# A change to a kernel

A Trainium2 kernel in raw Bass. Each change is traced through the code before it is run; then its result is given, and at the end why.

## The inputs

The reference program's inputs, by name, type and shape:

~~~text
x: float32 [64, 128, 256]
ctx_1024: float32 [64, 128, 256]
mask_BxSxS2_ff1: float32 [64, 128, 128]
g_xattn: float32 [1]
g_ffn: float32 [1]
L0_xattn_Wq: float32 [256, 256]
L0_xattn_bq: float32 [256]
L0_xattn_Wk: float32 [256, 256]
L0_xattn_bk: float32 [256]
L0_xattn_Wv: float32 [256, 256]
L0_xattn_bv: float32 [256]
L0_xattn_Wo: float32 [256, 256]
L0_xattn_bo: float32 [256]
L0_ffn_gate_w: float32 [8, 256]
L0_ffn_w_gate: float32 [8, 1024, 256]
L0_ffn_w_up: float32 [8, 1024, 256]
L0_ffn_w_down: float32 [8, 256, 1024]
~~~

## The kernel

This version passes the check below. Parts that the changes do not touch are left out, as marked.

~~~python
from contextlib import ExitStack
import concourse.bass as bass
from concourse import mybir
F32 = mybir.dt.float32
F32R = mybir.dt.float32r
F16 = mybir.dt.float16
BF16 = mybir.dt.bfloat16
ALU = mybir.AluOpType
ACT = mybir.ActivationFunctionType
AXX = mybir.AxisListType.X
B, S, D = 64, 128, 256
H, DH = 16, 16
E, FF, K = 8, 1024, 32
P = 128
DC = D // P
FC = FF // P
GB = 4
G = B // GB
T = GB * S
HU = 4
UB = H // HU
U = GB * UB
HC = P // DH
VP = 3 * DH
# ... lines 25 to 30 left out
class Chain:
    def __init__(self, eng, sem, base=0):
        self.eng, self.sem, self.base, self.n = eng, sem, base, 0
    def mark(self, ins):
        self.n += 1
        ins.then_inc(self.sem, 1)
    def settle(self):
        self.eng.wait_ge(self.sem, self.base + self.n)
    def link(self, ins):
        self.mark(ins)
        self.settle()
class Room:
    def __init__(self, nc, ctx, tag):
        self.nc, self.ctx, self.tag = nc, ctx, tag
    def sb(self, name, shape, dt):
        return self.ctx.enter_context(self.nc.sbuf_tensor(f"{self.tag}_{name}", shape, dt))
    def ps(self, name, shape, dt):
        return self.ctx.enter_context(self.nc.psum_tensor(f"{self.tag}_{name}", shape, dt))
    def sem(self, name):
        return self.ctx.enter_context(self.nc.semaphore(f"{self.tag}_{name}"))
def raw(ap):
    return ap.bitcast(F32)
def constants(nc, keep, a):
    c = {
        "id32": keep.sb("id32", [P, P], F32),
        "id16": keep.sb("id16", [P, P], F16),
# ... lines 57 to 63 left out
    with ExitStack() as ctx:
# ... lines 65 to 69 left out
        def _(sp):
# ... lines 71 to 73 left out
        def _(act):
# ... lines 75 to 77 left out
        def _(pool):
            chain = Chain(pool, pool_link)
# ... lines 80 to 85 left out
            for name in ("id32", "id16", "idb"):
                chain.mark(nc.gpsimd.affine_select(out=c[name][:], in_=c[name][:], compare_op=ALU.not_equal, fill=1.0,
                                                   base=0, pattern=[[-1, P]], channel_multiplier=1))
            for half in range(DC):
                v = c["own"][:, half, :, :]
                for sign, base in ((1, K * EC * half), (-1, K - 1 - K * EC * half)):
                    chain.link(nc.gpsimd.affine_select(out=v, in_=v, compare_op=ALU.is_ge, fill=0.0, base=base,
# ... lines 93 to 99 stand in the diff
        WN = ("q", "k", "v", "o")
        wraw = r.sb("wraw", [P, DC, D], F32)
        whi = {n: r.sb(f"w{n}hi", [P, DC, D], F32R) for n in WN}
        wlo = {n: r.sb(f"w{n}lo", [P, DC, D], F32R) for n in WN}
        gateT = r.sb("gateT", [P, DC, E], F32)
        bqk = r.sb("bqk", [P, 2, DC], F32)
        bvo = r.sb("bvo", [P, 2, D], F32)
        minus_half = r.sb("minus_half", [P, GB], F32)
        after = r.sb("after", [P, 4], F32)
        eps = r.sb("eps", [P, GB], F32)
        x_in = r.sb("x_in", [P, GB, D], F32)
        x_res = r.sb("x_res", [P, GB, D], F32)
# ... lines 112 to 118 stand in the diff
        rstd = r.sb("rstd", [P, 2, GB], F32)
        xn = r.sb("xn", [P, GB, D], F32)
        xnhi = r.sb("xnhi", [P, DC, T], F32R)
        xnlo = r.sb("xnlo", [P, DC, T], F32R)
        qhi = r.sb("qhi", [P, 2, DC, T], F32R)
        qlo = r.sb("qlo", [P, 2, DC, T], F32R)
        kk = r.sb("kk", [P, 2, DC, T], F32R)
        kb = [r.sb(f"kb{i}", [P, 2, DC, HC, 2 * S], F32R) for i in range(2)]
        v32 = r.sb("v32", [P, 2, D], F32)
        vr = r.sb("vr", [P, 2, D], F32)
# ... lines 129 to 137 stand in the diff
        on = r.sb("on", [P, 2, GB, D], F32)
# ... lines 139 to 145 stand in the diff
        lsum = r.sb("lsum", [P, GB], F32)
        score_ps = [r.ps(f"score{i}", [P, HU, S], F32) for i in range(2)]
        pT_ps = [r.ps(f"pT_ps{i}", [P, 2, HU, S], F16) for i in range(2)]
        o_ps = [r.ps(f"o_ps{i}", [P, 512], F32) for i in range(2)]
        m_ps = [r.ps(f"m_ps{i}", [P, 512], F32) for i in range(2)]
        w_loaded, w_split, w_link = r.sem("w_loaded"), r.sem("w_split"), r.sem("w_link")
        w_hi = r.sem("w_hi")
        const_loaded, bias_ready = r.sem("const_loaded"), r.sem("bias_ready")
# ... lines 154 to 166 stand in the diff
        pT_out = [r.sem("pT_out_even"), r.sem("pT_out_odd")]
        o_read, on_ready = r.sem("o_read"), r.sem("on_ready")
        oT_full, ohi_ready, o_split = r.sem("oT_full"), r.sem("ohi_ready"), r.sem("o_split")
        wo_full, x2_ready, stats2_ready, rstd2_ready, xln_ready = (
            r.sem(n) for n in ("wo_full", "x2_ready", "stats2_ready", "rstd2_ready", "xln_ready"))
        xres_biased = r.sem("xres_biased")
        xlnT_full, xlnT_out, lg_full, lg_out, lgx_ready, aff_ready = (
            r.sem(n) for n in ("xlnT_full", "xlnT_out", "lg_full", "lg_out", "lgx_ready", "aff_ready"))
        x2_stored, xln_stored = r.sem("x2_stored"), r.sem("xln_stored")
        x_v = a["x"].rearrange("(g b) p d -> g p b d", b=GB)
        y_v = a["ctxT"].rearrange("(c p) (g t) -> g p c t", p=P, t=T)
        mask_v = a["mask"].rearrange("(g b) q k -> g q b k", b=GB)
# ... lines 179 to 195 stand in the diff
            for n, name in enumerate(WN):
                if n:
                    sp.wait_ge(w_split, n)
                sp.dma_start(wraw[:], a[f"w{name}T"].rearrange("(c p) n -> p c n", p=P)).then_inc(w_loaded, 16)
            sp.dma_start(gateT[:], a["gateT"].rearrange("(c p) n -> p c n", p=P)).then_inc(const_loaded, 16)
            with nc.allow_non_contiguous_dma(reason="bias columns, once"):
                sp.dma_start(bqk[:, 0, :], a["bq"].rearrange("(c p) -> p c", p=P)).then_inc(const_loaded, 16)
# ... lines 203 to 235 stand in the diff
            sp.wait_ge(xln_stored, 16 * G)
        @block.gpsimd
        def _(pool):
# ... lines 239 to 242 left out
            pool.wait_ge(rstd_link, 1)
            pool.wait_ge(bias_ready, 1)
            def rsqrt(n, ready, done, base):
# ... lines 246 to 273 stand in the diff
            pe.wait_ge(w_split, 4)
            pe.wait_ge(const_loaded, 80)
            def three(out, whi_, wlo_, xhi_, xlo_, first, last):
# ... lines 277 to 285 stand in the diff
                    pair, t = b // 2, slice((b % 2) * S, (b % 2 + 1) * S)
                    u = (g - 1) * U + s
                    if s == 0:
                        pe.wait_ge(q_split, g * 2)
                    if s % (U // 2) == 0:
                        pe.wait_ge(k_spread[pair], g * 16 * 2 * HC)
                    if not isinstance(g, int) or g > 1 or s >= 2:
                        pe.wait_ge(negs_ready, u - 1)
                    q1 = qhi[:, old, ch, b * S:(b + 1) * S]
                    q2 = qlo[:, old, ch, b * S:(b + 1) * S]
# ... lines 296 to 339 stand in the diff
                                                           on[:, par, b, ch * P:(ch + 1) * P], c["id32"][:])
                            last.then_inc(oT_full, 1)
                    if has_c and C_WO <= s < C_WO + GB:
                        b = s - C_WO
                        if b == 0:
                            pe.wait_ge(o_split, (g - 1) * 2)
                        t = slice(b * S, (b + 1) * S)
# ... lines 347 to 349 left out
                        if b % 2:
                            last.then_inc(wo_full, 1)
                    if has_c and s == C_LNT:
                        pe.wait_ge(xln_ready, g - 1)
# ... lines 354 to 358 left out
                    if has_c and s == C_LG:
                        pe.wait_ge(xlnT_out, (g - 1) * 2)
                        for b in range(GB):
                            for ch in range(DC):
                                last = nc.tensor.matmul(m_ps[0][:, b * E:(b + 1) * E], xlnT[:, ch, b * S:(b + 1) * S],
                                                        gateT[:, ch, :], start=(ch == 0), stop=(ch == DC - 1))
# ... lines 365 to 375 stand in the diff
                                                           xn[:, b, ch * P:(ch + 1) * P], c["id32"][:])
                            last.then_inc(xnT_full, 1)
                    if has_a and s in (A_Q, A_K):
                        name, hi, lo, full = ("q", xnhi, xnlo, q_full) if s == A_Q else ("k", yhi, ylo, k_full)
                        if s == A_Q:
                            pe.wait_ge(xn_split, (g + 1) * 2)
                        else:
                            pe.wait_ge(y_split, (g + 1) * 2)
                            pe.wait_ge(yhi_ready, g + 1)
# ... lines 385 to 391 left out
                    if has_a and A_V <= s < A_V + GB:
                        b = s - A_V
                        if b == 0:
                            pe.wait_ge(k_split, (g + 1) * 2)
# ... lines 396 to 399 left out
                        if b % 2:
                            last.then_inc(v_full, 1)
            steps(pe, step)
        @block.scalar
        def _(act):
            for n, name in enumerate(WN):
# ... lines 406 to 444 stand in the diff
                        nc.scalar.activation(lgx[:], lg[:], ACT.Exp).then_inc(lg_out, 1)
# ... lines 446 to 459 stand in the diff
                        for ch in range(DC):
                            act.wait_ge(k_full, g * 2 + ch + 1)
                            if not isinstance(g, int) or g > 0:
                                for pair in range(2):
# ... lines 464 to 469 stand in the diff
            for n, name in enumerate(WN):
                dve.wait_ge(w_hi, n + 1)
                nc.vector.scalar_tensor_tensor(out=wlo[name][:], in0=wraw[:], scalar=-0.25 if name == "q" else 1.0,
                                               in1=whi[name][:], op0=ALU.mult, op1=ALU.subtract).then_inc(w_split, 1)
            dve.wait_ge(const_loaded, 80)
            nc.vector.tensor_scalar(bvo[:, 1, :], bvo[:, 1, :], c["tg"][:, 0:1], None, ALU.mult).then_inc(w_link, 1)
            nc.vector.tensor_scalar(bqk[:, 0, :], bqk[:, 0, :], -0.25, None, ALU.mult).then_inc(w_link, 1)
            dve.wait_ge(w_link, 2)
            nc.vector.tensor_copy(after[:, 0:2], bqk[:, 0, :]).then_inc(bias_ready, 1)
            def norm(x_tile, out, n, chain, ready, rstd_done, count, done):
                for b in range(GB):
                    chain.mark(nc.vector.bn_stats(stats[:, n, b, :], x_tile[:, b, :]))
                chain.settle()
                nc.vector.tensor_copy(after[:, 2 + n:3 + n], stats[:, n, 0, 0:1])
                for b in range(GB):
                    last = nc.vector.bn_aggr(mv[:, n, b, :], stats[:, n, b, :])
                last.then_inc(ready, 1)
            def normalise(x_tile, out, n, rstd_done, count, done):
                dve.wait_ge(rstd_done, count)
                for b in range(GB):
# ... lines 490 to 517 stand in the diff
                            last = nc.vector.tensor_tensor_reduce(
# ... lines 519 to 552 stand in the diff
                            nc.vector.tensor_tensor(olo[:, ch, :], m_ps[ch][:], ohi[:, ch, :], ALU.subtract).then_inc(o_split, 1)
                    if has_c and s in (C_WO + 1, C_WO + 3):
                        n = (s - C_WO) // 2
# ... lines 556 to 562 stand in the diff
                            in1=x_res[:, 2 * n:2 * n + 2, :], op0=ALU.mult, op1=ALU.add).then_inc(x2_ready, 1)
                    if has_c and s == C_WO + 3:
                        dve.wait_ge(x2_ready, (g - 1) * 2)
                        norm(x2, xln, 1, Chain(dve, ln2_link, (g - 2) * GB), stats2_ready, None, None, None)
                    if has_c and s == C_WO + 4:
                        if not isinstance(g, int) or g > 2:
                            dve.wait_ge(xln_stored, (g - 2) * 16)
                            dve.wait_ge(xlnT_full, (g - 2) * 2)
                        normalise(x2, xln, 1, rstd2_ready, g - 1, xln_ready)
                    if has_c and s == C_LG:
                        chain = Chain(dve, soft_link, (g - 2) * 5)
                        dve.wait_ge(lg_full, g - 1)
                        l3 = m_ps[0][:, 0:GB * E].rearrange("p (b e) -> p b e", e=E)
                        chain.link(nc.vector.tensor_reduce(lmax[:], l3, AXX, ALU.max))
                        nc.vector.tensor_tensor(lg[:], l3, lmax[:].unsqueeze(2).to_broadcast([P, GB, E]),
                                                ALU.subtract).then_inc(lgx_ready, 1)
                        dve.wait_ge(lg_out, g - 1)
# ... lines 580 to 584 left out
                    if has_a and s == A_XT:
                        for ch in range(DC):
                            dve.wait_ge(xnhi_ready, g * 2 + ch + 1)
                            nc.vector.tensor_tensor(xnlo[:, ch, :], m_ps[ch][:], xnhi[:, ch, :], ALU.subtract).then_inc(xn_split, 1)
                    if has_a and s == A_Q:
                        for ch in range(DC):
                            dve.wait_ge(qhi_ready, g * 2 + ch + 1)
                            nc.vector.scalar_tensor_tensor(out=qlo[:, par, ch, :], in0=m_ps[ch][:], scalar=bqk[:, 0, ch:ch + 1],
                                                           in1=qhi[:, par, ch, :], op0=ALU.add, op1=ALU.subtract).then_inc(q_split, 1)
                    if has_a and s == A_K:
                        for ch in range(DC):
                            dve.wait_ge(khi_ready, g * 2 + ch + 1)
                            nc.vector.scalar_tensor_tensor(out=kk[:, 1, ch, :], in0=m_ps[ch][:], scalar=bqk[:, 1, ch:ch + 1],
# ... lines 598 to 613 stand in the diff
        r = Room(nc, ctx, "g")
        work = r.sb("work", [P, RT, S], F32)
        top = r.sb("top", [P, RT, 8], F32)
        sel = r.sb("sel", [P, RT, S], F32)
        ones = r.sb("ones", [P, S], F32)
        rank = r.sb("rank", [P, RT, S], F32)
# ... lines 620 to 635 left out
        link, tr_full, pos_full, pos_out, aff_split = (r.sem(n) for n in ("link", "tr_full", "pos_full", "pos_out", "aff_split"))
        rank_ready = r.sem("rank_ready")
        x_loaded = [r.sem("x_loaded0"), r.sem("x_loaded1")]
# ... lines 639 to 642 left out
        xln_v = xln_dram.rearrange("(g b) p d -> g p b d", b=GB)
# ... lines 644 to 653 left out
        def _(sp):
            def load(g, par):
                sp.dma_start(xg[:, par], xln_v[g]).then_inc(x_loaded[par], 16)
            load(0, 0)
            load(1, 1)
            def step(g, par):
                sp.wait_ge(ghi_ready, (g + 1) * 4)
                sp.wait_ge(glo_ready, (g + 1) * 4)
                for x, t in ((0, ghi), (1, glo)):
                    for ch in range(DC):
                        dst = rows_dram[x, ch, g].rearrange("e p n -> p e n")
                        sp.dma_start(dst, raw(t[:, par, ch]).rearrange("p e b k -> p e (b k)")).then_inc(stored[par], 16)
# ... lines 666 to 678 left out
        def _(pe):
# ... lines 680 to 686 left out
            def step(g, par):
                pe.wait_ge(hot_ready, g + 1)
                pe.wait_ge(xlo_ready, g + 1)
                for ch in range(DC):
                    for n in range(2):
                        bank = x_ps[ch * 2 + n]
# ... lines 693 to 718 left out
        def _(act):
            def step(g, par):
                act.wait_ge(x_loaded[par], (g - par) * 8 + 16)
                if not isinstance(g, int) or g > 0:
                    act.wait_ge(x_full, g * 4)
                nc.scalar.activation(xhi[:], xg[:, par], ACT.Copy).then_inc(xhi_ready, 1)
                act.wait_ge(hot_ready, g + 1)
                if not isinstance(g, int) or g > 0:
                    act.wait_ge(g_full, g)
                nc.scalar.activation(hotb[:], hot[:, par].bitcast(F32), ACT.Copy).then_inc(hotb_ready, 1)
                for ch in range(DC):
                    for n in range(2):
                        act.wait_ge(x_full, g * 4 + ch * 2 + n + 1)
                        if later(g) and ch == 0 and n == 0:
                            act.wait_ge(stored[par], (g - par) * 32)
                        nc.scalar.activation(ghi[:, par, ch, :, 2 * n:2 * n + 2, :].rearrange("p e b k -> p b e k"),
                                             x_ps[ch * 2 + n][:], ACT.Copy).then_inc(ghi_ready, 1)
                act.wait_ge(hT_full, g + 1)
                nc.scalar.activation(c["onehotT"][:, bass.ds(g * GB, GB)], hT_ps[:], ACT.Copy).then_inc(hT_out, 1)
            pairs(act, step)
        @block.gpsimd
        def _(pool):
            def step(g, par):
                pool.wait_ge(xhi_ready, g + 1)
                nc.gpsimd.tensor_tensor(xlo[:], xg[:, par], xhi[:], ALU.subtract).then_inc(xlo_ready, 1)
            pairs(pool, step)
        @block.vector
        def _(dve):
            chain = Chain(dve, link)
# ... lines 748 to 795 left out
def experts(nc, c, a, rows_dram, out_dram):
    with ExitStack() as ctx:
# ... lines 798 to 808 left out
        yT = r.sb("yT", [P, DC, 512], F32)
# ... lines 810 to 814 left out
        w_loaded, w_hi, w_split = r.sem("w_loaded"), r.sem("w_hi"), r.sem("w_split")
        x_loaded = [r.sem("x_loaded0"), r.sem("x_loaded1")]
# ... lines 817 to 835 left out
        def _(sp):
# ... lines 837 to 877 left out
        def _(pe):
# ... lines 879 to 925 left out
        def _(act):
# ... lines 927 to 957 left out
        def _(dve):
# ... lines 959 to 997 left out
def combine(nc, c, a, x2_dram, rows_out_dram, y_dram):
    CB = 2
    with ExitStack() as ctx:
# ... lines 1001 to 1015 left out
        x2_v = x2_dram.rearrange("(n b) p d -> n p b d", b=CB)
        y_v = y_dram.rearrange("(n b) p d -> n p b d", b=CB)
# ... lines 1018 to 1029 left out
            def step(n, par):
                if later(n, 1):
                    sp.wait_ge(lo_ready, n - 1)
                    sp.wait_ge(y_ready, n - 1)
                sp.dma_start(rows[:, par], rows_v[n]).then_inc(loaded[par], 16)
                sp.dma_start(xres[:, par], x2_v[n]).then_inc(res_loaded[par], 16)
# ... lines 1036 to 1038 left out
            def step(n, par):
                if later(n, 1):
                    pool.wait_ge(full, n - 1)
                nc.gpsimd.tensor_copy(hot[:, par], c["onehotT"][:, bass.ds(n * CB, CB)]).then_inc(hot_ready, 1)
# ... lines 1043 to 1045 left out
            def step(n, par):
                act.wait_ge(gate_ready, n + 1)
                act.wait_ge(loaded[par], (n - par) * 8 + 16)
                if later(n, 1):
                    act.wait_ge(full, n - 1)
                for b in range(CB):
                    for h in range(DC):
                        last = nc.scalar.activation(rhi[:, par, b, h, :], rows[:, par, b, h, :], ACT.Copy,
                                                    scale=gate[:, par, b, h:h + 1])
                last.then_inc(hi_ready, 1)
                act.wait_ge(y_ready, n + 1)
                act.dma_start(y_v[n], y[:, par]).then_inc(stored[par], 16)
# ... lines 1058 to 1062 left out
            def step(n, par):
                pe.wait_ge(hot_ready, n + 1)
                pe.wait_ge(lo_ready, n + 1)
                if later(n, 1):
                    pe.wait_ge(y_ready, n - 1)
                for b in range(CB):
                    for h in range(DC):
                        for part, x in enumerate((rhi, rlo)):
                            last = nc.tensor.matmul(ps[par][:, b, :], hot[:, par, b, h, :], x[:, par, b, h, :],
                                                    start=(h == 0 and part == 0), stop=(h == DC - 1 and part == 1))
                last.then_inc(full, 1)
# ... lines 1074 to 1095 left out
def program(nc, a, y_dram):
    x2_dram = nc.dram_tensor("x2_scratch", [B, S, D], F32, kind="Internal").ap()
    xln_dram = nc.dram_tensor("xln_scratch", [B, S, D], F32, kind="Internal").ap()
# ... lines 1099 to 1128 left out
~~~

## The check

Each version is built for the chip and then run in the instruction-level simulator with its race detector on. The run must end, and the outputs must be finite and agree with the reference within bounds. A version can fail by a data race, a semaphore race, a deadlock, NaN or inf, wrong values, a read of memory that it has not written, or a refusal by the build. The simulator fills memory that was never written with NaN and refuses most reads of bytes that still belong to an earlier tile.

## Change 1, to the kernel above

~~~diff
--- before.py
+++ after.py
@@ -93,7 +93,7 @@
                                                        pattern=[[0, 3], [-sign * K, E]], channel_multiplier=sign))
             chain.settle()
     return c
-LT, LP = 3, 4
+LE, LH, LO, LT, LP, LD = 0, 2, 2, 4, 5, 6
 def attention(nc, c, a, x2_dram, xln_dram):
     with ExitStack() as ctx:
         r = Room(nc, ctx, "a")
@@ -112,7 +112,7 @@
         yT = r.sb("yT", [P, DC, T], F32)
         yhi = r.sb("yhi", [P, DC, T], F32R)
         ylo = r.sb("ylo", [P, DC, T], F32R)
-        mask = r.sb("mask", [P, GB, S], F32)
+        mask = wraw[:].rearrange("p c n -> p (c n)").rearrange("p (b q) -> p b q", b=GB)
         far = r.sb("far", [P, 2, GB, S], F32)
         stats = r.sb("stats", [P, 2, GB, 6], F32)
         mv = r.sb("mv", [P, 2, GB, 2], F32)
@@ -129,9 +129,9 @@
         v3 = r.sb("v3", [P, 2, GB, H, 3, DH], BF16)
         negs = r.sb("negs", [P, 2, HU, S], F32)
         negmax = r.sb("negmax", [P, 2, HU], F32)
-        prob = r.sb("prob", [P, 2, HU, S], F32)
+        prob = r.sb("prob", [P, 4, HU, S], F32)
         sums = r.sb("sums", [P, 2, H], F32)
-        rinv = r.sb("rinv", [P, H], F32)
+        rinv = r.sb("rinv", [P, 2, H], F32)
         phl = r.sb("phl", [P, 4, 2, HU, S], F16)
         pT = r.sb("pT", [P, 2, 2, HU, S], F16)
         osum = r.sb("osum", [P, 2, H // 2, DH], F32)
@@ -139,7 +139,7 @@
         ohi, olo = xnhi, xnlo
         x2 = r.sb("x2", [P, GB, D], F32)
         xln = r.sb("xln", [P, GB, D], F32)
-        xlnT = r.sb("xlnT", [P, DC, T], F32)
+        xlnT = x_in[:].rearrange("p b d -> p (b d)").rearrange("p (c t) -> p c t", c=DC)
         lg = r.sb("lg", [P, GB, E], F32)
         lgx = r.sb("lgx", [P, GB, E], F32)
         lmax = r.sb("lmax", [P, GB], F32)
@@ -154,13 +154,14 @@
         kb_zero = r.sem("kb_zero")
         x_loaded, y_loaded, mask_loaded, xres_loaded = (r.sem(n) for n in ("x_loaded", "y_loaded", "mask_loaded", "xres_loaded"))
         y_split, yhi_ready = r.sem("y_split"), r.sem("yhi_ready")
-        ln_link, ln2_link, v_link, soft_link, on_link = (r.sem(n) for n in ("ln_link", "ln2_link", "v_link", "soft_link", "on_link"))
+        ln_link, ln2_link, soft_link, on_link = (r.sem(n) for n in ("ln_link", "ln2_link", "soft_link", "on_link"))
         stats_ready, rstd_ready, xn_ready, rstd_link = (r.sem(n) for n in ("stats_ready", "rstd_ready", "xn_ready", "rstd_link"))
         xnT_full, xnhi_ready, xn_split = r.sem("xnT_full"), r.sem("xnhi_ready"), r.sem("xn_split")
         q_full, qhi_ready, q_split = r.sem("q_full"), r.sem("qhi_ready"), r.sem("q_split")
         k_full, khi_ready, k_split = r.sem("k_full"), r.sem("khi_ready"), r.sem("k_split")
         k_spread = [r.sem("k_spread0"), r.sem("k_spread1")]
         v_full, v_ready, far_ready = r.sem("v_full"), r.sem("v_ready"), r.sem("far_ready")
+        v32_ready, v1_ready, vr_ready, v2_ready = (r.sem(n) for n in ("v32_ready", "v1_ready", "vr_ready", "v2_ready"))
         score_full, negs_ready, prob_ready = r.sem("score_full"), r.sem("negs_ready"), r.sem("prob_ready")
         phi_ready, plo_ready = r.sem("phi_ready"), r.sem("plo_ready")
         pT_full, pv_done = r.sem("pT_full"), r.sem("pv_done")
@@ -179,17 +180,32 @@
         x2_v = x2_dram.rearrange("(g b) p d -> g p b d", b=GB)
         xln_v = xln_dram.rearrange("(g b) p d -> g p b d", b=GB)
         def steps(eng, step):
-            step(0, 0, True, False, False)
-            step(1, 1, True, True, False)
-            with eng.Fori(1, G // 2) as i:
-                step(i * 2, 0, True, True, True)
-                step(i * 2 + 1, 1, True, True, True)
-            step(G, 0, False, True, True)
-            step(G + 1, 1, False, False, True)
-        C_OT, C_WO, C_LNT, C_LG = 0, 2, 7, 9
-        C_RSTD = 5
-        A_XT, A_Q, A_K, A_V = 10, 12, 13, 14
-        SLOT = U + LP
+            step(-1, 1, False, False, False, True)
+            step(0, 0, True, False, False, True)
+            step(1, 1, True, True, False, True)
+            step(2, 0, True, True, True, True)
+            step(3, 1, True, True, True, True)
+            with eng.Fori(2, G // 2 - 1) as i:
+                step(i * 2, 0, True, True, True, True)
+                step(i * 2 + 1, 1, True, True, True, True)
+            step(G - 2, 0, True, True, True, True)
+            step(G - 1, 1, True, True, True, False)
+            step(G, 0, False, True, True, False)
+            step(G + 1, 1, False, False, True, False)
+        def by_head(t):
+            return t[:].rearrange("p b (h d) -> p (b h) d", d=DH)
+        def v_parts(par, n):
+            return [v3[:, par, 2 * n:2 * n + 2, :, i, :].rearrange("p b h d -> p (b h) d") for i in range(3)]
+        def lagging(g, s, lag, has_b, has_c):
+            if s >= lag:
+                return (s - lag, 1, (g - 1) * U + s - lag) if has_b else None
+            return (s - lag + U, 2, (g - 2) * U + s - lag + U) if has_c else None
+        def early(n, first):
+            return isinstance(n, int) and n < first
+        A_XT, A_Q, A_K, A_V = 0, 1, 3, 4
+        C_OT, C_WO, C_LNT, C_LG = 8, 9, 14, 15
+        C_RSTD = 13
+        L_STATS, L_Y, L_XN, A_FAR = 7, 8, 10, 3
         block = ctx.enter_context(nc.Block())
         @block.sync
         def _(sp):
@@ -203,33 +219,41 @@
                 sp.dma_start(bqk[:, 1, :], a["bk"].rearrange("(c p) -> p c", p=P)).then_inc(const_loaded, 16)
             sp.dma_start(bvo[:, 0, :], a["bv"].partition_broadcast(P)).then_inc(const_loaded, 16)
             sp.dma_start(bvo[:, 1, :], a["bo"].partition_broadcast(P)).then_inc(const_loaded, 16)
-            def step(g, par, has_a, has_b, has_c):
+            def step(g, par, has_a, has_b, has_c, has_l):
+                if has_l:
+                    if not early(g, 0):
+                        if not early(g, 3):
+                            sp.wait_ge(lg_full, g - 2)
+                        sp.wait_ge(y_split, (g + 1) * 2)
+                        sp.wait_ge(xn_ready, g + 1)
+                    sp.dma_start(x_in[:], x_v[g + 1]).then_inc(x_loaded, 16)
+                    sp.dma_start(yT[:], y_v[g + 1]).then_inc(y_loaded, 16)
                 if has_a:
-                    if not isinstance(g, int) or g > 0:
-                        sp.wait_ge(y_split, g * 2)
-                        sp.wait_ge(xn_ready, g)
+                    if not early(g, 1):
                         sp.wait_ge(far_ready, g)
-                    sp.dma_start(x_in[:], x_v[g]).then_inc(x_loaded, 16)
-                    sp.dma_start(yT[:], y_v[g]).then_inc(y_loaded, 16)
-                    sp.dma_start(mask[:], mask_v[g]).then_inc(mask_loaded, 16)
+                    else:
+                        sp.wait_ge(w_split, 4)
+                    sp.dma_start(mask, mask_v[g]).then_inc(mask_loaded, 16)
                 if has_c:
-                    if not isinstance(g, int) or g > 2:
+                    if not early(g, 3):
                         sp.wait_ge(x2_ready, (g - 2) * 2)
                     sp.dma_start(x_res[:], x_v[g - 2]).then_inc(xres_loaded, 16)
-                    sp.wait_ge(x2_ready, (g - 1) * 2)
-                    sp.dma_start(x2_v[g - 2], x2[:]).then_inc(x2_stored, 16)
-                    sp.wait_ge(xln_ready, g - 1)
-                    sp.dma_start(xln_v[g - 2], xln[:]).then_inc(xln_stored, 16)
-                if has_a:
-                    sp.wait_ge(k_split, (g + 1) * 2)
-                    for pair in range(2):
-                        if not isinstance(g, int) or g > 0:
+                for pair in range(2):
+                    if has_a:
+                        sp.wait_ge(k_split, (g + 1) * 2)
+                        if not early(g, 1):
                             sp.wait_ge(score_full, g * U - U // 2 + pair * U // 2)
                         for h in range(HC):
                             for x in range(2):
                                 sp.dma_start(raw(kb[pair][h * DH:(h + 1) * DH, x, :, h, :]),
                                              raw(kk[h * DH:(h + 1) * DH, x, :, pair * 2 * S:(pair + 1) * 2 * S])
                                              ).then_inc(k_spread[pair], 16)
+                    if has_c and pair == 0:
+                        sp.wait_ge(x2_ready, (g - 1) * 2)
+                        sp.dma_start(x2_v[g - 2], x2[:]).then_inc(x2_stored, 16)
+                if has_c:
+                    sp.wait_ge(xln_ready, g - 1)
+                    sp.dma_start(xln_v[g - 2], xln[:]).then_inc(xln_stored, 16)
             sp.wait_ge(kb_zero, 2)
             steps(sp, step)
             sp.wait_ge(x2_stored, 16 * G)
@@ -246,28 +270,35 @@
                 nc.gpsimd.tensor_tensor(rstd[:, n, :], mv[:, n, :, 1], eps[:], ALU.add).then_inc(rstd_link, 1)
                 pool.wait_ge(rstd_link, base)
                 nc.gpsimd.tensor_tensor(rstd[:, n, :], rstd[:, n, :], minus_half[:], ALU.pow).then_inc(done, 1)
-            def step(g, par, has_a, has_b, has_c):
-                if has_a:
-                    pool.wait_ge(stats_ready, g + 1)
-                    first = g if isinstance(g, int) and g < 2 else g + (g - 2)
-                    rsqrt(0, stats_ready, rstd_ready, first + 2)
-                    for h in range(DC):
-                        pool.wait_ge(yhi_ready, g + 1)
-                        nc.gpsimd.tensor_tensor(ylo[:, h, :], yT[:, h, :], yhi[:, h, :], ALU.subtract).then_inc(y_split, 1)
-                for s in range(U + 1):
-                    if has_b and s < U:
-                        u = (g - 1) * U + s
+            def step(g, par, has_a, has_b, has_c, has_l):
+                for s in range(U):
+                    if at := lagging(g, s, LO, has_b, has_c):
+                        v, back, u = at
                         pool.wait_ge(phi_ready, u + 1)
-                        nc.gpsimd.tensor_tensor(phl[:, s % 4, 1], prob[:, s % 2], phl[:, s % 4, 0],
+                        nc.gpsimd.tensor_tensor(phl[:, v % 4, 1], prob[:, v % 4], phl[:, v % 4, 0],
                                                 ALU.subtract).then_inc(plo_ready, 1)
+                    if has_l and s == L_STATS:
+                        pool.wait_ge(stats_ready, g + 2)
+                        rsqrt(0, stats_ready, rstd_ready, 1 + (g + 2) + (0 if early(g, 2) else g - 2))
+                    if has_l and s == L_Y:
+                        for h in range(DC):
+                            pool.wait_ge(yhi_ready, g + 2)
+                            nc.gpsimd.tensor_tensor(ylo[:, h, :], yT[:, h, :], yhi[:, h, :], ALU.subtract).then_inc(y_split, 1)
                     if has_c and s == 2:
                         pool.wait_ge(xres_loaded, (g - 1) * 16)
                         nc.gpsimd.tensor_tensor(x_res[:], x_res[:], bvo[:, 1:2, :].to_broadcast([P, GB, D]),
                                                 ALU.add).then_inc(xres_biased, 1)
                     if has_c and s == C_RSTD:
                         pool.wait_ge(stats2_ready, g - 1)
-                        before = G if isinstance(g, int) and g >= G else g + 1
-                        rsqrt(1, stats2_ready, rstd2_ready, 1 + before + (g - 1))
+                        norms = G if isinstance(g, int) and g >= G - 1 else g + 2
+                        rsqrt(1, stats2_ready, rstd2_ready, 1 + norms + (g - 1))
+                    if has_a and s in (A_V + 2, A_V + 4):
+                        n = (s - A_V) // 2 - 1
+                        v1, v2, v3_ = v_parts(par, n)
+                        pool.wait_ge(v1_ready, g * 2 + n + 1)
+                        nc.gpsimd.tensor_tensor(by_head(vr), by_head(v32), v1, ALU.subtract).then_inc(vr_ready, 1)
+                        pool.wait_ge(v2_ready, g * 2 + n + 1)
+                        nc.gpsimd.tensor_tensor(v3_, by_head(vr), v2, ALU.subtract).then_inc(v_ready, 1)
             steps(pool, step)
         @block.tensor
         def _(pe):
@@ -277,9 +308,8 @@
                 nc.tensor.matmul(out, whi_, xhi_, start=first, stop=False)
                 nc.tensor.matmul(out, whi_, xlo_, start=False, stop=False)
                 return nc.tensor.matmul(out, wlo_, xhi_, start=False, stop=last)
-            def step(g, par, has_a, has_b, has_c):
+            def step(g, par, has_a, has_b, has_c, has_l):
                 old = 1 - par
-                c_ = g - 2
                 def scores(s):
                     b, m = s // UB, s % UB
                     ch, h0 = m // 2, (m % 2) * HU
@@ -296,44 +326,42 @@
                     k1 = kb[pair][:, 0, ch, h0:h0 + HU, t]
                     k2 = kb[pair][:, 1, ch, h0:h0 + HU, t]
                     three(score_ps[s % 2][:], q1, q2, k1, k2, True, True).then_inc(score_full, 1)
-                def transposes(s):
-                    u = (g - 1) * U + s
+                def transposes(v, back, u):
                     pe.wait_ge(plo_ready, u + 1)
-                    if not isinstance(g, int) or g > 1 or s >= 2:
-                        pe.wait_ge(pT_out[s % 2], (g - 1) * (U // 2) + s // 2)
+                    if not early(u, 2):
+                        pe.wait_ge(pT_out[v % 2], (g - back) * (U // 2) + v // 2)
                     for part in range(2):
                         for h in range(HU):
-                            last = nc.tensor.transpose(pT_ps[s % 2][:, part, h, :], phl[:, s % 4, part, h, :], c["id16"][:])
+                            last = nc.tensor.transpose(pT_ps[v % 2][:, part, h, :], phl[:, v % 4, part, h, :], c["id16"][:])
                     last.then_inc(pT_full, 1)
-                def values(s):
-                    b, m = s // UB, s % UB
-                    u = (g - 1) * U + s
-                    if s == 0:
-                        pe.wait_ge(v_ready, g * 2)
-                    pe.wait_ge(pT_out[s % 2], (g - 1) * (U // 2) + s // 2 + 1)
-                    if m % 2 == 0 and (not isinstance(g, int) or g > 1 or s >= UB):
-                        pe.wait_ge(o_read, (g - 1) * GB * 2 + b * 2 + m // 2 - 1)
+                def values(v, back, u):
+                    b, m = v // UB, v % UB
+                    pe.wait_ge(v_ready, (g - back + 1) * 2)
+                    pe.wait_ge(pT_out[v % 2], (g - back) * (U // 2) + v // 2 + 1)
+                    if m % 2 == 0 and not early(u, UB):
+                        pe.wait_ge(o_read, (g - back) * GB * 2 + b * 2 + m // 2 - 1)
                     bank = o_ps[m // 2]
                     for h in range(HU):
                         at = ((m % 2) * HU + h) * VP
                         for part in range(2):
-                            last = nc.tensor.matmul(bank[:, at:at + VP], pT[:, s % 2, part, h, :],
-                                                    v3[:, old, b, m * HU + h, :, :].rearrange("p n d -> p (n d)"),
+                            last = nc.tensor.matmul(bank[:, at:at + VP], pT[:, v % 2, part, h, :],
+                                                    v3[:, old if back == 1 else par, b, m * HU + h, :, :].rearrange("p n d -> p (n d)"),
                                                     start=(part == 0), stop=(part == 1))
                     last.then_inc(pv_done, 1)
-                for s in range(SLOT):
-                    if has_b and s < U:
+                for s in range(U):
+                    if has_b:
                         scores(s)
-                    if has_b and 0 <= s - LT < U:
-                        transposes(s - LT)
-                    if has_b and 0 <= s - LP < U:
-                        values(s - LP)
+                    if at := lagging(g, s, LT, has_b, has_c):
+                        transposes(*at)
+                    if at := lagging(g, s, LP, has_b, has_c):
+                        values(*at)
                     if has_c and s == C_OT:
                         pe.wait_ge(on_ready, (g - 1) * GB * 2)
-                        if isinstance(g, int) and g > G:
-                            pe.wait_ge(lg_out, g - 2)
+                        if has_a:
+                            pe.wait_ge(v32_ready, (g + 1) * 2)
                         else:
-                            pe.wait_ge(v_ready, g * 2)
+                            pe.wait_ge(v32_ready, G * 2)
+                            pe.wait_ge(lgx_ready, g - 2)
                         for ch in range(DC):
                             for b in range(GB):
                                 last = nc.tensor.transpose(m_ps[ch][:, b * S:(b + 1) * S],
@@ -365,11 +393,11 @@
                         last.then_inc(lg_full, 1)
                     if has_a and s == A_XT:
                         pe.wait_ge(xn_ready, g + 1)
-                        if has_c:
-                            pe.wait_ge(lg_out, g - 1)
-                            pe.wait_ge(xlnT_out, (g - 1) * 2)
-                        elif g > 0:
-                            pe.wait_ge(v_ready, g * 2)
+                        if not early(g, 3):
+                            pe.wait_ge(lgx_ready, g - 2)
+                            pe.wait_ge(xlnT_out, (g - 2) * 2)
+                        elif not early(g, 1):
+                            pe.wait_ge(v32_ready, g * 2)
                         for ch in range(DC):
                             for b in range(GB):
                                 last = nc.tensor.transpose(m_ps[ch][:, b * S:(b + 1) * S],
@@ -406,39 +434,36 @@
                 act.wait_ge(w_loaded, 16 * (n + 1))
                 nc.scalar.activation(whi[name][:], wraw[:], ACT.Copy, scale=-0.25 if name == "q" else 1.0).then_inc(w_hi, 1)
             act.wait_ge(bias_ready, 1)
-            def step(g, par, has_a, has_b, has_c):
-                old = 1 - par
-                for s in range(SLOT):
-                    if has_b and s < U:
-                        u = (g - 1) * U + s
+            def step(g, par, has_a, has_b, has_c, has_l):
+                for s in range(U):
+                    if at := lagging(g, s, LE, has_b, has_c):
+                        v, back, u = at
+                        b, m = v // UB, v % UB
                         act.wait_ge(negs_ready, u + 1)
-                        if not isinstance(g, int) or g > 1 or s >= 2:
-                            act.wait_ge(plo_ready, u - 1)
-                        b, m = s // UB, s % UB
-                        if s % UB == 0 and (not isinstance(g, int) or g > 1 or b >= 2):
-                            act.wait_ge(on_ready, ((g - 1) * GB + b - 1) * 2)
+                        if not early(u, 4):
+                            act.wait_ge(plo_ready, u - 3)
+                        if m == 0 and not early(u, 2 * UB):
+                            act.wait_ge(on_ready, (g - back) * GB * 2 + (b - 1) * 2)
                         for h in range(HU):
-                            last = nc.scalar.activation(prob[:, s % 2, h, :], negs[:, s % 2, h, :], ACT.Exp, scale=-1.0,
-                                                        bias=negmax[:, s % 2, h:h + 1],
+                            last = nc.scalar.activation(prob[:, v % 4, h, :], negs[:, v % 2, h, :], ACT.Exp, scale=-1.0,
+                                                        bias=negmax[:, v % 2, h:h + 1],
                                                         accum_out=sums[:, b % 2, m * HU + h:m * HU + h + 1])
                         last.then_inc(prob_ready, 1)
-                    if has_b and 0 <= s - LT < U and (s - LT) % 2 == 0:
-                        v = s - LT
-                        u = (g - 1) * U + v
+                    if (at := lagging(g, s, LT, has_b, has_c)) and at[0] % 2 == 0:
+                        v, back, u = at
                         act.wait_ge(pT_full, u + 1)
-                        if not isinstance(g, int) or g > 1 or v >= 2:
+                        if not early(u, 2):
                             act.wait_ge(pv_done, u - 1)
                         nc.scalar.activation(pT[:, 0], pT_ps[0][:], ACT.Copy).then_inc(pT_out[0], 1)
                     if has_c and s == C_OT:
                         for ch in range(DC):
                             act.wait_ge(oT_full, (g - 2) * 2 + ch + 1)
-                            act.wait_ge(q_full, (g if not isinstance(g, int) or g < G else G) * 2)
+                            act.wait_ge(q_full, (g + 1 if has_a else G) * 2)
                             nc.scalar.activation(ohi[:, ch, :], m_ps[ch][:], ACT.Copy).then_inc(ohi_ready, 1)
                     if has_c and s == C_LNT:
                         for ch in range(DC):
                             act.wait_ge(xlnT_full, (g - 2) * 2 + ch + 1)
-                            if not isinstance(g, int) or g > 2:
-                                act.wait_ge(lg_full, g - 2)
+                            act.wait_ge(xn_ready, g + 2 if has_l else G)
                             nc.scalar.activation(xlnT[:, ch, :], m_ps[ch][:], ACT.Copy).then_inc(xlnT_out, 1)
                     if has_c and s == C_LG:
                         act.wait_ge(lgx_ready, g - 1)
@@ -446,14 +471,16 @@
                     if has_a and s == A_XT:
                         for ch in range(DC):
                             act.wait_ge(xnT_full, g * 2 + ch + 1)
-                            if has_c:
-                                act.wait_ge(wo_full, (g - 1) * 2)
-                            elif g > 0:
+                            if not early(g, 3):
+                                act.wait_ge(wo_full, (g - 2) * 2)
+                            elif not early(g, 1):
                                 act.wait_ge(q_full, g * 2)
                             nc.scalar.activation(xnhi[:, ch, :], m_ps[ch][:], ACT.Copy).then_inc(xnhi_ready, 1)
                     if has_a and s == A_Q:
                         for ch in range(DC):
                             act.wait_ge(q_full, g * 2 + ch + 1)
+                            if not early(g, 2):
+                                act.wait_ge(score_full, (g - 1) * U)
                             nc.scalar.activation(qhi[:, par, ch, :], m_ps[ch][:], ACT.Identity,
                                                  bias=bqk[:, 0, ch:ch + 1]).then_inc(qhi_ready, 1)
                     if has_a and s == A_K:
@@ -464,6 +491,15 @@
                                     act.wait_ge(k_spread[pair], g * 16 * 2 * HC)
                             nc.scalar.activation(kk[:, 0, ch, :], m_ps[ch][:], ACT.Identity,
                                                  bias=bqk[:, 1, ch:ch + 1]).then_inc(khi_ready, 1)
+                    if has_a and s in (A_V + 2, A_V + 4):
+                        n = (s - A_V) // 2 - 1
+                        v1, v2, _ = v_parts(par, n)
+                        act.wait_ge(v32_ready, g * 2 + n + 1)
+                        if not early(g, 2):
+                            act.wait_ge(pv_done, (g - 1) * U)
+                        nc.scalar.activation(v1, by_head(v32), ACT.Copy).then_inc(v1_ready, 1)
+                        act.wait_ge(vr_ready, g * 2 + n + 1)
+                        nc.scalar.activation(v2, by_head(vr), ACT.Copy).then_inc(v2_ready, 1)
             steps(act, step)
         @block.vector
         def _(dve):
@@ -490,28 +526,16 @@
                     last = nc.vector.tensor_scalar(out[:, b, :], x_tile[:, b, :], mv[:, n, b, 0:1], rstd[:, n, b:b + 1],
                                                    ALU.subtract, ALU.mult)
                 last.then_inc(done, 1)
-            def step(g, par, has_a, has_b, has_c):
+            def step(g, par, has_a, has_b, has_c, has_l):
                 old = 1 - par
-                if has_a:
-                    dve.wait_ge(x_loaded, (g + 1) * 16)
-                    norm(x_in, xn, 0, Chain(dve, ln_link, g * GB), stats_ready, None, None, None)
-                    dve.wait_ge(y_loaded, (g + 1) * 16)
-                    if not isinstance(g, int) or g > 0:
-                        dve.wait_ge(v_full, g * 2)
-                    nc.vector.tensor_copy(yhi[:], yT[:]).then_inc(yhi_ready, 1)
-                    dve.wait_ge(mask_loaded, (g + 1) * 16)
-                    nc.vector.tensor_scalar(far[:, par], mask[:], -1.0, -1e9, ALU.add, ALU.mult).then_inc(far_ready, 1)
-                    if not isinstance(g, int) or g > 0:
-                        dve.wait_ge(xnT_full, g * 2)
-                    normalise(x_in, xn, 0, rstd_ready, g + 1, xn_ready)
-                for s in range(SLOT + 2):
-                    if has_b and s < U:
+                for s in range(U):
+                    if has_b:
                         u = (g - 1) * U + s
                         b = s // UB
                         dve.wait_ge(score_full, u + 1)
                         if s == 0:
                             dve.wait_ge(far_ready, g)
-                        if not isinstance(g, int) or g > 1 or s >= 2:
+                        if not early(u, 2):
                             dve.wait_ge(prob_ready, u - 1)
                         nc.vector.tensor_copy(after[:, s % 2:s % 2 + 1], score_ps[s % 2][:, 0, 0:1])
                         for h in range(HU):
@@ -519,34 +543,48 @@
                                 out=negs[:, s % 2, h, :], in0=score_ps[s % 2][:, h, :], in1=far[:, old, b, :], scale=1.0,
                                 scalar=3.0e38, op0=ALU.add, op1=ALU.min, accum_out=negmax[:, s % 2, h:h + 1])
                         last.then_inc(negs_ready, 1)
-                    if has_b and 0 <= s - 1 < U:
-                        v = s - 1
-                        u = (g - 1) * U + v
+                    if at := lagging(g, s, LH, has_b, has_c):
+                        v, back, u = at
                         dve.wait_ge(prob_ready, u + 1)
-                        if not isinstance(g, int) or g > 1 or v >= 4:
+                        if not early(u, 4):
                             dve.wait_ge(pT_full, u - 3)
-                        nc.vector.tensor_copy(phl[:, v % 4, 0], prob[:, v % 2]).then_inc(phi_ready, 1)
-                    if has_b and 0 <= s - LT < U and (s - LT) % 2:
-                        v = s - LT
-                        u = (g - 1) * U + v
+                        nc.vector.tensor_copy(phl[:, v % 4, 0], prob[:, v % 4]).then_inc(phi_ready, 1)
+                    if (at := lagging(g, s, LT, has_b, has_c)) and at[0] % 2:
+                        v, back, u = at
                         dve.wait_ge(pT_full, u + 1)
-                        if not isinstance(g, int) or g > 1 or v >= 2:
+                        if not early(u, 2):
                             dve.wait_ge(pv_done, u - 1)
                         nc.vector.tensor_copy(pT[:, 1], pT_ps[1][:]).then_inc(pT_out[1], 1)
-                    v = s - LP - 1
-                    if has_b and 0 <= v < U and v % 2:
-                        u = (g - 1) * U + v
+                    if (at := lagging(g, s, LD, has_b, has_c)) and at[0] % 2:
+                        v, back, u = at
                         b, half = v // UB, (v % UB) // 2
+                        n = (g - back) * (U // 2) + (v - 1) // 2
                         hs = slice(half * HC, (half + 1) * HC)
-                        chain = Chain(dve, on_link, (g - 1) * (U // 2) + (v - 1) // 2)
+                        chain = Chain(dve, on_link, n)
+                        chain.mark(nc.vector.reciprocal(rinv[:, b % 2, hs], sums[:, b % 2, hs]))
                         dve.wait_ge(pv_done, u + 1)
                         nc.vector.tensor_reduce(osum[:, half], o_ps[half][:, 0:HC * VP].rearrange("p (h n d) -> p h d n", n=3, d=DH),
                                                 AXX, ALU.add).then_inc(o_read, 1)
-                        chain.link(nc.vector.reciprocal(rinv[:, hs], sums[:, b % 2, hs]))
-                        dve.wait_ge(o_read, (g - 1) * GB * 2 + b * 2 + half + 1)
+                        chain.settle()
+                        dve.wait_ge(o_read, n + 1)
                         nc.vector.tensor_tensor(
-                            on[:, old, b, half * P:(half + 1) * P].rearrange("p (h d) -> p h d", d=DH), osum[:, half],
-                            rinv[:, hs].unsqueeze(2).to_broadcast([P, HC, DH]), ALU.mult).then_inc(on_ready, 1)
+                            on[:, old if back == 1 else par, b, half * P:(half + 1) * P].rearrange("p (h d) -> p h d", d=DH),
+                            osum[:, half], rinv[:, b % 2, hs].unsqueeze(2).to_broadcast([P, HC, DH]), ALU.mult).then_inc(on_ready, 1)
+                    if has_a and s == A_FAR:
+                        dve.wait_ge(mask_loaded, (g + 1) * 16)
+                        nc.vector.tensor_scalar(far[:, par], mask, -1.0, -1e9, ALU.add, ALU.mult).then_inc(far_ready, 1)
+                    if has_l and s == L_STATS:
+                        dve.wait_ge(x_loaded, (g + 2) * 16)
+                        norm(x_in, xn, 0, Chain(dve, ln_link, (g + 1) * GB), stats_ready, None, None, None)
+                    if has_l and s == L_Y:
+                        dve.wait_ge(y_loaded, (g + 2) * 16)
+                        if has_a:
+                            dve.wait_ge(v_full, (g + 1) * 2)
+                        nc.vector.tensor_copy(yhi[:], yT[:]).then_inc(yhi_ready, 1)
+                    if has_l and s == L_XN:
+                        if has_a:
+                            dve.wait_ge(xnT_full, (g + 1) * 2)
+                        normalise(x_in, xn, 0, rstd_ready, g + 2, xn_ready)
                     if has_c and s == C_OT:
                         for ch in range(DC):
                             dve.wait_ge(ohi_ready, (g - 2) * 2 + ch + 1)
@@ -556,7 +594,7 @@
                         dve.wait_ge(wo_full, (g - 2) * 2 + n + 1)
                         if n == 0:
                             dve.wait_ge(xres_biased, g - 1)
-                            if not isinstance(g, int) or g > 2:
+                            if not early(g, 3):
                                 dve.wait_ge(x2_stored, (g - 2) * 16)
                         nc.vector.scalar_tensor_tensor(
                             out=x2[:, 2 * n:2 * n + 2, :], in0=m_ps[n][:].rearrange("p (b d) -> p b d", b=2), scalar=c["tg"][:, 0:1],
@@ -598,16 +636,11 @@
                                                            in1=kk[:, 0, ch, :], op0=ALU.add, op1=ALU.subtract).then_inc(k_split, 1)
                     if has_a and s in (A_V + 1, A_V + 3):
                         n = (s - A_V) // 2
-                        chain = Chain(dve, v_link, (g * 2 + n) * 4)
                         dve.wait_ge(v_full, g * 2 + n + 1)
-                        part = [v3[:, par, 2 * n:2 * n + 2, :, i, :].rearrange("p b h d -> p (b h) d") for i in range(3)]
-                        flat = lambda t: t[:].rearrange("p b (h d) -> p (b h) d", d=DH)
-                        chain.link(nc.vector.tensor_tensor(v32[:], m_ps[n][:].rearrange("p (b d) -> p b d", b=2),
-                                                           bvo[:, 0:1, :].to_broadcast([P, 2, D]), ALU.add))
-                        chain.link(nc.vector.tensor_copy(part[0], flat(v32)))
-                        chain.link(nc.vector.tensor_tensor(flat(vr), flat(v32), part[0], ALU.subtract))
-                        chain.link(nc.vector.tensor_copy(part[1], flat(vr)))
-                        nc.vector.tensor_tensor(part[2], flat(vr), part[1], ALU.subtract).then_inc(v_ready, 1)
+                        if not early(g, 1) or n:
+                            dve.wait_ge(v_ready, g * 2 + n)
+                        nc.vector.tensor_tensor(v32[:], m_ps[n][:].rearrange("p (b d) -> p b d", b=2),
+                                                bvo[:, 0:1, :].to_broadcast([P, 2, D]), ALU.add).then_inc(v32_ready, 1)
             steps(dve, step)
 def gather(nc, c, a, xln_dram, rows_dram):
     with ExitStack() as ctx:
~~~

### Trace

1. The hunks in order.
- Constants: the lags become LE 0, LH 2, LO 2, LT 4, LP 5, LD 6.
- Buffers: `mask` becomes a view of `wraw`, and `xlnT` a view of `x_in`. `prob` goes to 4 slots and `rinv` to 2.
- Semaphores: `v_link` goes. `v32_ready`, `v1_ready`, `vr_ready` and `v2_ready` come.
- `steps`: a step -1 and a flag `has_l` are added, the loop is `Fori(2, G // 2 - 1)`, and `lagging` carries units into the next step. A_XT=0, A_Q=1, A_K=3, A_V=4, C_OT=8, C_WO=9, C_LNT=14, C_LG=15.
- SP: x and y loads run one group ahead, and the stores are reordered.
- Pool: norm, `ylo` and the third part of v move inside the unit loop.
- PE: transposes and values use the lags, with new waits on `m_ps`.
- ACT: the exp uses 4 slots; `v1` and `v2` are added.
- DVE: every block moves into `range(U)`, and the reciprocal comes before the `pv_done` wait.

2. Are the aliases the right size and free in time? `wraw` has DC*D = 512 floats and `mask` GB*S = 512. `x_in` has 1024 and `xlnT` DC*T = 1024. The first mask load follows `sp.wait_ge(w_split, 4)`, and later ones follow `far_ready, g`. ACT writes `xlnT` after `xn_ready, g + 2`, once x for group g+1 is consumed. The next x load waits for `lg_full, g - 2`: at g=3 that is 1, given by step 2. Both aliases are ordered.

3. Does the step list cover every group? G = 16. Steps -1 to 3 are followed by the loop i=2..6, which is g=4..13, then 14, 15, 16, 17. Step g prepares group g+1 for g=-1..14, 16 in all. For `rstd_link`, step 2 norm 0 waits for 1+4+0 = 5 (initial 1 plus four norms), and norm 1 waits for 1+4+1 = 6. The last norm 1, at g=17, waits for 1+16+16 = 33. These agree.

4. Can the v chain block itself? DVE writes `v32` for n=0 at s=5. ACT and Pool split it at s=6, and `v_ready` reaches 2g+1. DVE at s=7 waits for exactly `g * 2 + n` = 2g+1. ACT's overwrite of `v3[par]` waits for `pv_done, (g - 1) * U`; PE finishes group g-2, v=15, at s=4 and the write is at s=6. Pool reads `vr` again only after `v2_ready`, which follows `vr_ready`, so its write has completed. The chain advances.

5. Do the slots of `prob`, `phl` and `o_ps` hold? Exp for u waits for `plo_ready, u - 3`, so unit u-4 has been read by Pool, and by DVE before it. `phl` waits for `pT_full, u - 3`. In `values`, b=1, m=0 waits for `o_read` ≥ 1, which DVE gives at s=7 for v=1, while PE needs it at s=9. Each slot is released before reuse.

6. `sums` has two slots, so ACT at m == 0 waits: `act.wait_ge(on_ready, (g - back) * GB * 2 + (b - 1) * 2)`, skipped only for u < 8. When is that count reached? For a unit v = 4b, it asks for both halves of batch b-2, whose last unit is v-5. DVE handles that unit under LD = 6, one slot after ACT's slot. ACT at slot s therefore waits for DVE at slot s+1. That is harmless only if DVE can finish slot s without anything ACT issues after the exp.

7. First trip, step 1, s=8: u=8, b=2, count 0+2 = 2. The units v=1 and v=3 give it, at DVE slots 7 and 9. DVE slot 8 does negs(8) with `prob_ready` ≥ 7, the copy of v=6 with `prob_ready` ≥ 7, and the L_Y copy with `v_full` ≥ 4. None of these needs ACT's slot 8. PE slot 8 does values v=3, needing `pT_out[1]` ≥ 2 from DVE slot 7. DVE slot 9 then runs, and ACT is released. At s=12 the count is 4, reached by v=7 at slot 13. Step 1 has no C block, so that passes too.

8. Step 2, s=0: g=2, par 0, `has_a`, `has_b` and `has_c` all true. LE=0 gives v=0, back=1, u=16; m=0 and u is not below 8. ACT waits for `on_ready` ≥ 1*8 + (-1)*2 = 6. In step 1 DVE reached v = 15-6 = 9, so the odd units are 1, 3, 5, 7, 9 and `on_ready` = 5. The sixth is v=11. `lagging(2, 1, 6, ...)` returns v = 1-6+16 = 11, so DVE does it in step 2 at s=1.

9. Can DVE reach s=1? Its s=0 work in step 2 is:
- negs(0), with `prob_ready` ≥ 15, already given;
- the `phl` copy for v=14, with `prob_ready` ≥ 15;
- v=12 under LT is even, so it is ACT's, and v=10 under LD is even, so there is nothing.

Then comes the unchanged block `if has_a and s == A_XT:` with `dve.wait_ge(xnhi_ready, g * 2 + ch + 1)`, which for ch=0 is 5. Steps 0 and 1 gave `xnhi_ready` = 4. The fifth comes from ACT's `if has_a and s == A_XT` block, which stands after the exp in the same slot. ACT is held at `on_ready` ≥ 6.

10. Could another engine break the ring? `on_ready` is incremented only by DVE's final `tensor_tensor`, and `xnhi_ready` only by ACT's Copy. The Trainium skill describes the ScalarE and VectorE queues as strict FIFO, so neither engine runs its later block past the blocked instruction. PE can complete the xn transposes, since `xn_ready` ≥ 3 comes from step 1 at s=10, but that releases neither wait. The ring is ACT waiting for DVE at s=1, and DVE at s=0 waiting for ACT at s=0.

11. Is the ring already present in the old order? There A_XT was 10, not a multiple of UB, and units were finished inside their own step, so `on_ready` did not straddle the step edge. The new A_XT = 0 together with LD = 6 creates it.

12. Remaining place: C_OT = 8 is also a multiple of UB. ACT at s=8 waits for `on_ready` of v=3, at DVE s=9, while DVE at s=8 in C_OT waits for `ohi_ready`, which ACT issues after its exp. This is a second ring of the same form, reached only if the first were absent. SP's waits and `k_spread` counts show no earlier stop.

13. Weighing: aliases, parity, counts and slots close, and no unordered access was found in the printed lines before step 2. The ring at g=2, s=0 depends on no timing and is met on every schedule. The forecast is a run that stops with ACT at `on_ready` ≥ 6 and DVE at `xnhi_ready` ≥ 5.

Verdict before the run: it deadlocks (chance of passing: 3 in 100).

### Result

The version deadlocked.

~~~text
DeadlockException: Deadlock detected!
simulate(): machine quiescent with 27 timeline(s) still parked — deadlock:
  core 0 I-1595: parked on SemWait { wait: SyncWait { sync_type: semaphore, id: 149, ant_name: Some("a_pT_out_even"), wait_mode: sem_ge_imm, wait_value: Some(7), wait_reg: None }, receive_overhead_ns: 12 }
  core 0 I-206: parked on SemWait { wait: SyncWait { sync_type: semaphore, id: 132, ant_name: Some("a_k_split"), wait_mode: sem_ge_imm, wait_value: Some(6), wait_reg: None }, receive_overhead_ns: 0 }
  core 0 I-5575: parked on SemWait { wait: SyncWait { sync_type: semaphore, id: 152, ant_name: Some("a_on_ready"), wait_mode: sem_ge_imm, wait_value: Some(6), wait_reg: None }, receive_overhead_ns: 8 }
  core 0 I-645: parked on SemWait { wait: SyncWait { sync_type: semaphore, id: 145, ant_name: Some("a_phi_ready"), wait_mode: sem_ge_imm, wait_value: Some(16), wait_reg: None }, receive_overhead_ns: 35 }
[cut]
~~~

## Trying a fix

Steps 8 to 10 found it: I-5575 parked on `a_on_ready` 6 is ACT's exp at g=2, s=0, and `a_pT_out_even` 7 is PE downstream. Two `sums` slots demand a batch that finishes at DVE slot s+1; four slots remove this and step 12's ring.

~~~diff
--- before.py
+++ after.py
@@ -131,5 +131,5 @@
         negmax = r.sb("negmax", [P, 2, HU], F32)
         prob = r.sb("prob", [P, 4, HU, S], F32)
-        sums = r.sb("sums", [P, 2, H], F32)
+        sums = r.sb("sums", [P, 4, H], F32)
         rinv = r.sb("rinv", [P, 2, H], F32)
         phl = r.sb("phl", [P, 4, 2, HU, S], F16)
@@ -443,10 +443,10 @@
                         if not early(u, 4):
                             act.wait_ge(plo_ready, u - 3)
-                        if m == 0 and not early(u, 2 * UB):
-                            act.wait_ge(on_ready, (g - back) * GB * 2 + (b - 1) * 2)
+                        if m == 0 and not early(u, 4 * UB):
+                            act.wait_ge(on_ready, (g - back) * GB * 2 + (b - 3) * 2)
                         for h in range(HU):
                             last = nc.scalar.activation(prob[:, v % 4, h, :], negs[:, v % 2, h, :], ACT.Exp, scale=-1.0,
                                                         bias=negmax[:, v % 2, h:h + 1],
-                                                        accum_out=sums[:, b % 2, m * HU + h:m * HU + h + 1])
+                                                        accum_out=sums[:, b % 4, m * HU + h:m * HU + h + 1])
                         last.then_inc(prob_ready, 1)
                     if (at := lagging(g, s, LT, has_b, has_c)) and at[0] % 2 == 0:
@@ -562,5 +562,5 @@
                         hs = slice(half * HC, (half + 1) * HC)
                         chain = Chain(dve, on_link, n)
-                        chain.mark(nc.vector.reciprocal(rinv[:, b % 2, hs], sums[:, b % 2, hs]))
+                        chain.mark(nc.vector.reciprocal(rinv[:, b % 2, hs], sums[:, b % 4, hs]))
                         dve.wait_ge(pv_done, u + 1)
                         nc.vector.tensor_reduce(osum[:, half], o_ps[half][:, 0:HC * VP].rearrange("p (h n d) -> p h d n", n=3, d=DH),
~~~

Exp of batch b now waits for the batch four earlier, whose last unit is u-13 and which DVE finishes seven slots before, so neither s=0 nor s=8 closes a ring. At g=2, s=0 the count is 2 against 5 given. `sums` grows by 128 bytes per partition, less than the aliases freed. `rinv` keeps two slots; its reader and writer are both DVE, and as with `osum` the `on_link` wait of the next LD block stands between the read and the next write. A fault in step 2 or later, hidden until now, is the main risk. Chance of passing: 80 in 100.

The patched version passed the check.

The pass confirms that the two-slot `sums` wait was the fault and that no other stop or race lay behind it in this check; the patched version was not run on a chip. It cures: the ring is gone and the pipelining stays. It gives up 128 bytes per partition. Reuse of `rinv`, still two slots, rests on DVE's own `on_link` waits in the LD blocks between, which the race detector accepted.

## Why change 1 failed

The deciding rule is the code's program order, with the strict FIFO queues that the Trainium skill gives for ScalarE and VectorE. A chip would hang too (not run).

The patch's hunks belong together: the deeper buffer makes the weaker wait sound.

In the passing kernel every unit finished inside its own step, and DVE handled unit v-5 in ACT's own slot, before its later blocks.

The trace in hindsight. Steps 8 to 10 decided it, and they hold. The printed part of the message does not show DVE's own wait; Pool's park on `a_phi_ready` 16, which DVE gives at s=1, shows that DVE had not got past that copy. Step 11's remark on A_XT does not by itself clear the old order, where C_OT was 0 and A_Q was 12, both multiples of UB; the slots counted above do. Step 12's second ring recounts: at g=2, s=8 ACT would ask 8 + 2 = 10, given by v=3 at DVE s=9, while DVE's C_OT at s=8 waits for `ohi_ready`. The patched version lacks it, since it asks 8 - 2 = 6 there, and the sixth comes from v=11 at s=1. That ring itself was not run. The passing run also fits steps 2 to 5, whose aliases, parity, counts and slots the patch leaves untouched. The initial `rstd_link` value in step 3 leans on left-out lines, backed by the printed `pool.wait_ge(rstd_link, 1)`.

To carry over. When a software pipeline's lag grows, its units carry over into the next step or its other blocks move to new slots, recompute for each buffer-reuse wait the slot in which the other engine gives that count, and check that this engine needs nothing issued after the wait before it gets there.
